# A change to a kernel

A Trainium2 kernel in raw Bass. Each change is traced through the code before it is run; then its result is given, and at the end why.

## The inputs

From the reference program:

~~~python
kernel_name = 'mk_xattn_ffn_d4_seqx_r8_81bec6'
~~~

The reference program's inputs, by name, type and shape:

~~~text
x: float32 [32, 128, 128]
ctx_1024: float32 [32, 128, 128]
fside_Bx16_0: float32 [32, 16]
mask_BxS2_if0: int32 [32, 128]
L0_xattn_w_q: float32 [128, 128]
L0_xattn_b_q: float32 [128]
L0_xattn_w_k: float32 [128, 128]
L0_xattn_b_k: float32 [128]
L0_xattn_w_v: float32 [128, 128]
L0_xattn_b_v: float32 [128]
L0_xattn_w_out: float32 [128, 128]
L0_xattn_b_out: float32 [128]
L0_ffn_w_freq_real: float32 [128, 128]
L0_ffn_w_freq_imag: float32 [128, 128]
L0_ffn_bias: float32 [128]
L1_xattn_Wk: float32 [128, 128]
L1_xattn_bk: float32 [128]
L1_xattn_Wv: float32 [128, 128]
L1_xattn_bv: float32 [128]
L1_xattn_Wq: float32 [128, 128]
L1_xattn_bq: float32 [128]
L1_xattn_Woff: float32 [80, 128]
L1_xattn_boff: float32 [80]
L1_xattn_Wo: float32 [128, 128]
L1_xattn_bo: float32 [128]
L1_ffn_gate_w: float32 [8, 128]
L1_ffn_w_up: float32 [8, 384, 128]
L1_ffn_w_down: float32 [8, 128, 192]
L1_ffn_sg_gate: float32 [192, 128]
L1_ffn_sg_up: float32 [192, 128]
L1_ffn_sg_down: float32 [128, 192]
L2_xattn_ln1_w: float32 [128]
L2_xattn_ln1_b: float32 [128]
L2_xattn_ln2_w: float32 [128]
L2_xattn_ln2_b: float32 [128]
L2_xattn_Wq: float32 [128, 1024]
L2_xattn_Wkv: float32 [128, 2048]
L2_xattn_Wout: float32 [1024, 128]
L2_ffn_router_w: float32 [128, 8]
L2_ffn_router_b: float32 [8]
L2_ffn_w1: float32 [8, 128, 1024]
L2_ffn_w2: float32 [8, 512, 128]
L3_xattn_Wq: float32 [128, 128]
L3_xattn_bq: float32 [128]
L3_xattn_Wk: float32 [128, 128]
L3_xattn_bk: float32 [128]
L3_ffn_gate_w: float32 [64, 128]
L3_ffn_gate_bias: float32 [64]
L3_ffn_Wg: float32 [64, 88, 128]
L3_ffn_Wu: float32 [64, 88, 128]
L3_ffn_Wd: float32 [64, 128, 88]
L3_ffn_Sg: float32 [176, 128]
L3_ffn_Su: float32 [176, 128]
L3_ffn_Sd: float32 [128, 176]
~~~

## The kernel

This version passes the check below. Parts that the changes do not touch are left out, as marked.

~~~python
from contextlib import ExitStack
import numpy as np
import concourse.bass as bass
from concourse import mybir
F32 = mybir.dt.float32
BF16 = mybir.dt.bfloat16
I32 = mybir.dt.int32
U16 = mybir.dt.uint16
U32 = mybir.dt.uint32
ALU = mybir.AluOpType
ACT = mybir.ActivationFunctionType
X = mybir.AxisListType.X
ds = bass.ds
P = 128
B = 32
GB = 4
G = B // GB
GT = GB * P
# ... lines 19 to 21 left out
H = 16
ROW = P + 2
# ... lines 24 to 26 left out
    def __init__(self, sem, per, earlier=0):
        self.sem, self.per, self.credit = sem, per, per + 1 + earlier
    def at(self, g, n):
        return g * self.per + (self.credit + n)
# ... lines 31 to 33 left out
    def link(self, ins):
        self.n += 1
        ins.then_inc(self.sig.sem, 1)
        self.eng.wait_ge(self.sig.sem, self.sig.at(self.g, self.n))
# ... lines 38 to 48 left out
def more(g, b):
    return not isinstance(g, int) or g * GB + b < B
# ... lines 51 to 53 left out
    def link(self, ins):
        self.n += 1
        ins.then_inc(self.sig.sem, 1)
        self.eng.wait_ge(self.sig.sem, self.sig.at(0, self.n))
# ... lines 58 to 62 left out
    def take(self, n, dt=F32):
        words = n if dt == F32 else (n + 1) // 2
        assert self.used + words <= self.words, (self.used, words, self.words)
        at = self.words - self.used - words if self.from_end else self.used
        v = self.tensor[:, at:at + words]
        self.used += words
        return v if dt == F32 else v.bitcast(dt)
# ... lines 70 to 73 left out
        self.psum = ctx.enter_context(nc.psum_tensor("psum", [P, 8 * 512], F32))
        self.bank = [self.psum[:, i * 512:(i + 1) * 512] for i in range(8)]
# ... lines 76 to 90 left out
    def shared_counter(self, name, per, loops, credit=CREDIT):
        if name not in self.shared_sems:
            self.shared_sems[name] = [self.sem(name), 0]
            if credit:
                self.credits.append(Counter(self.shared_sems[name][0], credit - 1))
        entry = self.shared_sems[name]
        c = Counter(entry[0], per)
        c.credit = credit + entry[1]
        entry[1] += per * loops
        return c
def layernorm(core, src, start, dst_natural=None, dst_t=None, t_scale=None, t_bias=None, keep=None):
# ... lines 102 to 155 left out
    def pe(t):
        for s, value in start:
            t.wait_ge(s, value)
        with t.Fori(0, G) as g:
            for half in range(2):
                t.wait_ge(copied.sem, copied.at(g, half - 1))
                for b in (2 * half, 2 * half + 1):
                    xn_here = xn_done if keep is None else ring
                    t.wait_ge(xn_here.sem, xn_here.at(g, b + 1))
                    ins = nc.tensor.transpose(core.bank[half][:, b % 2 * P:(b % 2 + 1) * P],
                                              xn[:, b * P:(b + 1) * P], core.ident)
                ins.then_inc(turned.sem, 1)
    def act(a):
        with a.Fori(0, G) as g:
            for half in range(2):
                a.wait_ge(turned.sem, turned.at(g, half + 1))
                out = dst_t[:, ds(g * GT + half * 2 * P, 2 * P)]
                if t_scale is None:
                    ins = nc.scalar.activation(out, core.bank[half][:, 0:2 * P], ACT.Copy)
                else:
                    ins = nc.scalar.activation(out, core.bank[half][:, 0:2 * P], ACT.Identity,
                                               bias=t_bias, scale=t_scale)
# ... lines 178 to 181 left out
def stage_attention0(core, arena, start):
    nc, d, bank = core.nc, core.dram, core.bank
    DH, QUADS = P // H, H // GB
    SCALE = 1.0 / DH ** 0.5
    xnT, ctxT, x = core.xnT, core.ctxT, core.x
    w = arena.take(4 * P)
    wq, wk, wv, wo = (w[:, i * P:(i + 1) * P] for i in range(4))
    bqk = arena.take(2)
    qT, kT = arena.take(GT), arena.take(GT)
# ... lines 191 to 203 stand in the diff
    proj = core.shared_counter("att_proj", GB, G)
    qkv = core.shared_counter("att_qkv", 3 * GB, G)
    ct = core.shared_counter("att_ct", GB, G)
    qm_p = core.shared_counter("att_qm_p", GB, G)
    nat = core.shared_counter("att_nat", GB * QUADS, G)
    mx = core.shared_counter("att_mx", GB * QUADS, G)
    nms = core.shared_counter("att_nms", GB, G)
    nmt = core.shared_counter("att_nmt", GB, G)
# ... lines 212 to 221 stand in the diff
    def load(s):
        s.dma_start(w, d["a0_w"]).then_inc(w_in, 16)
        s.dma_start(bqk, d["a0_bqk"]).then_inc(w_in, 16)
        s.dma_start(core.bias_all, d["bias_rows"]).then_inc(w_in, 16)
# ... lines 226 to 232 stand in the diff
        def prepare(g, b):
            if not more(g, b):
                return
            p.wait_ge(proj.sem, proj.at(g, b - GB + 1))
            nc.gpsimd.tensor_copy(cT[:, b % GB * P:(b % GB + 1) * P], ctxT[:, ds((g * GB + b) * P, P)]) \
                .then_inc(ct.sem, 1)
            p.wait_ge(qkv.sem, qkv.at(g, 3 * b + 1))
            p.wait_ge(st.sem, st.at(g, (b - GB + 1) * QUADS))
            nc.gpsimd.tensor_tensor(
                qm[b % GB].rearrange("p (r q) -> p r q", r=4),
                qT[:, b % GB * P:(b % GB + 1) * P].unsqueeze(1).to_broadcast([P, 4, P]),
                row_mask.unsqueeze(2).to_broadcast([P, 4, P]), ALU.mult).then_inc(qm_p.sem, 1)
# ... lines 245 to 247 left out
    def dve(v):
# ... lines 249 to 251 left out
        def row_max(g, b):
            n = nm[:, b % 2 * H:b % 2 * H + H]
            v.wait_ge(nat.sem, nat.at(g, (b + 1) * QUADS))
            for t in range(QUADS):
                nc.vector.tensor_reduce(n[:, t * 4:t * 4 + 4], bank[t][:, :].rearrange("p (h k) -> p h k", h=4),
                                        X, ALU.max, negate=True).then_inc(mx.sem, 1)
        def split_max(g, b, c):
            n = nm[:, b % 2 * H:b % 2 * H + H]
            v.wait_ge(nmt.sem, nmt.at(g, b - 1))
            v.wait_ge(mx.sem, mx.at(g, (b + 1) * QUADS))
            parts = nm2[b % 2].rearrange("p (j s h) -> p j s h", s=2, h=H)
            every = n.unsqueeze(1).to_broadcast([P, 4, H])
# ... lines 264 to 281 stand in the diff
            if b:
                normalise(g, b - 1, c)
            if more(g, b + 1):
                split_max(g, b + 1, c)
            if b:
                update(g, b - 1)
        c = Chain(v, chain, 0)
        row_max(0, 0)
# ... lines 290 to 293 left out
        update(G - 1, GB - 1)
    def pe(t):
        fns["pe"](t)
        t.wait_ge(w_in, 80)
        t.wait_ge(ln_sem, ln_n)
        def rows(j):
            return slice(j * 32, (j + 1) * 32)
        def natural(g, b):
# ... lines 302 to 309 stand in the diff
                                           kT[rows(j), b % GB * P:(b % GB + 1) * P], start=True, stop=True)
                    if r == 3:
                        ins.then_inc(nat.sem, 1)
        def turn_max(g, b):
            t.wait_ge(nms.sem, nms.at(g, b + 1))
            t.wait_ge(nmc.sem, nmc.at(g, b))
            if more(g, b + 1):
                t.wait_ge(qkv.sem, qkv.at(g, 3 * (b + 2)))
            nc.tensor.transpose(bank[7][:, 0:P // 2].bitcast(BF16), nm2[b % 2], core.ident_b).then_inc(nmt.sem, 1)
        def turned_scores(g, b, pair):
            t.wait_ge(ex.sem, ex.at(g, b * QUADS + pair * 2))
            quads = (2 * pair, 2 * pair + 1)
            for q in quads:
                nc.tensor.matmul(bank[4 + q % 2], kT[rows(q), b % GB * P:(b % GB + 1) * P], qm[b % GB][rows(q), :],
                                 start=True, stop=False)
            for r in range(4):
                for q in quads:
                    h = q * 4 + r
                    ins = nc.tensor.matmul(bank[4 + q % 2][:, r * P:(r + 1) * P],
                                           core.sel_head[rows(q), h * P:(h + 1) * P], nmT[b % 2][rows(q), :],
# ... lines 330 to 356 stand in the diff
            t.wait_ge(qkv.sem, qkv.at(g, 3 * b))
            at = ds((g * GB + b) * P, P)
            nc.tensor.matmul(bank[7][:, P:2 * P], wq, xnT[:, at], start=True, stop=True)
            nc.tensor.matmul(bank[7][:, 2 * P:3 * P], wk, ctxT[:, at], start=True, stop=True)
            t.wait_ge(ct.sem, ct.at(g, b + 1))
            nc.tensor.matmul(bank[7][:, 3 * P:4 * P], cT[:, b % GB * P:(b % GB + 1) * P], wv, start=True, stop=False)
            nc.tensor.matmul(bank[7][:, 3 * P:4 * P], core.ones_row, core.bias["a0_v"], start=False, stop=True) \
                .then_inc(proj.sem, 1)
        def step(g, b):
            t.wait_ge(nmc.sem, nmc.at(g, b + 1))
            turned_scores(g, b, 0)
# ... lines 368 to 384 stand in the diff
        project(0, 1)
        natural(0, 0)
# ... lines 387 to 400 stand in the diff
            nc.scalar.activation(nmT[b % 2], bank[7][:, 0:P // 2].bitcast(BF16), ACT.Copy).then_inc(nmc.sem, 1)
# ... lines 402 to 413 stand in the diff
            a.wait_ge(proj.sem, proj.at(g, b + 1))
            a.wait_ge(qm_p.sem, qm_p.at(g, b - GB + 1))
            slot = slice(b % GB * P, (b % GB + 1) * P)
# ... lines 417 to 430 stand in the diff
        copy_qkv(0, 1)
# ... lines 432 to 438 stand in the diff
    x, xnT = core.x, core.xnT
    cos, sin, msin = (core.const[n] for n in ("dft_cos", "dft_sin", "dft_msin"))
    w = arena.take(2 * P)
    wr, wi = w[:, 0:P], w[:, P:2 * P]
    ab, m = arena.take(2 * P), arena.take(P)
    xT = arena.take(GT)
    fns, ln_done = layernorm(core, x, start, dst_t=xnT)
    w_in = core.sem("f0_w_in")
    pre, prec = core.sem("f0_pre"), core.sem("f0_prec")
    ct = core.counter("f0_ct", 2)
    yd = core.counter("f0_yd", 2)
    xd = core.counter("f0_xd", 2)
    def load(s):
        s.dma_start(w, d["f0_w"]).then_inc(w_in, 16)
    def pool(p):
        fns["pool"](p)
        p.wait_ge(*ln_done)
        with p.Fori(0, G) as g:
            for half in range(2):
                p.wait_ge(yd.sem, yd.at(g, half - 1))
                nc.gpsimd.tensor_copy(xT[:, half * 2 * P:(half + 1) * 2 * P],
                                      xnT[:, ds(g * GT + half * 2 * P, 2 * P)]).then_inc(ct.sem, 1)
    def pe(t):
# ... lines 462 to 471 left out
        with t.Fori(0, G) as g:
            for half in range(2):
                t.wait_ge(ct.sem, ct.at(g, half + 1))
                t.wait_ge(xd.sem, xd.at(g, half - 1))
                for b in range(2):
                    out = bank[2 + half][:, b * P:(b + 1) * P]
                    nc.tensor.matmul(out, xT[:, (half * 2 + b) * P:(half * 2 + b + 1) * P], m, start=True, stop=False)
                    ins = nc.tensor.matmul(out, core.ones_row, core.bias["ffn0"], start=False, stop=True)
                ins.then_inc(yd.sem, 1)
    def act(a):
        fns["act"](a)
        a.wait_ge(pre, 1)
        nc.scalar.activation(ab, bank[4][:, 0:2 * P], ACT.Copy).then_inc(prec, 1)
        a.wait_ge(pre, 2)
        nc.scalar.activation(m, bank[5][:, 0:P], ACT.Copy, scale=1.0 / P).then_inc(prec, 1)
    def dve(v):
        fns["dve"](v)
        with v.Fori(0, G) as g:
            for half in range(2):
                v.wait_ge(yd.sem, yd.at(g, half + 1))
                xs = x[:, ds(g * GT + half * 2 * P, 2 * P)]
                nc.vector.tensor_tensor(xs, xs, bank[2 + half][:, 0:2 * P], ALU.add).then_inc(xd.sem, 1)
    return dict(load=load, pool=pool, dve=dve, pe=pe, act=act), [(xd.sem, xd.at(G, 0))]
# ... lines 495 to 504 left out
def stage_attention1(core, arena, start):
    nc, d, bank = core.nc, core.dram, core.bank
    x, xnT, ctxT = core.x, core.xnT, core.ctxT
    NK, DH = 5, P // H
    R = H * NK
# ... lines 510 to 513 left out
    SCALE = 0.5 / DH ** 0.5
    w = arena.take(P + R + 2 * P + P)
    wq, woff, wkv, wo = w[:, 0:P], w[:, P:P + R], w[:, P + R:3 * P + R], w[:, 3 * P + R:4 * P + R]
# ... lines 517 to 520 left out
    om, ones, slen, rslen = arena.take(B), arena.take(P), arena.take(B), arena.take(B)
    qpT, qn = arena.take(GT), arena.take(GT)
    cT = arena.take(GT)
    t_, n_, m_, ix, i0, dx = (arena.take(GB * R) for _ in range(6))
    w01 = arena.take(GB * R * 2)
    rows = arena.take(GB * 2 * P, BF16)
    rT = arena.take(2 * 2 * P, BF16)
    kvs = [arena.take(3 * GT, BF16) for _ in range(2)]
    kvr = arena.take(2 * P)
    oh = [arena.take(8 * P, BF16) for _ in range(4)]
    prod = arena.take(2 * R * DH)
    s2, sc, ee, pw, aw = (arena.take(n) for n in (2 * R, R, R, R, 2 * R))
    mxs, sm = arena.take(H), arena.take(H)
    gv = [arena.take(2 * R * DH) for _ in range(2)]
    pv = arena.take(2 * R * DH)
# ... lines 536 to 560 left out
    gat = core.shared_counter("att_av", NO, G)
# ... lines 562 to 567 left out
    cxd = core.shared_counter("att_aot", GB, G)
    cxt = core.shared_counter("att_aoc", GB, G)
    cxc = core.counter("a1_cxc", GB)
    yd = core.shared_counter("att_yd", GB, G)
    xd = core.shared_counter("att_xd", GB, G)
# ... lines 573 to 586 left out
    def pool(p):
        for sem, n in start:
            p.wait_ge(sem, n)
        nc.gpsimd.memset(ones, 1.0).then_inc(set_, 1)
        rv = rows.rearrange("p (c r) -> p c r", r=P)
# ... lines 592 to 600 left out
        def split_kv(g, b):
            p.wait_ge(kvd.sem, kvd.at(g, b + 1))
            k4 = parts(b)
            nc.gpsimd.tensor_tensor(k4[:, 1, 0], kvr, ones[:, 0:1].to_broadcast([P, 2 * P]), ALU.mult).then_inc(kvl.sem, 1)
# ... lines 605 to 624 left out
    def pe(t):
# ... lines 626 to 629 left out
        nc.tensor.matmul(bank[7][:, 0:B], ones, om, start=True, stop=True).then_inc(lens, 1)
        t.wait_ge(lens, 2)
        t.wait_ge(*ln_done)
        def project_q(g, b):
            nc.tensor.matmul(bank[6], wq, xnT[:, ds((g * GB + b) * P, GT)], start=True, stop=True).then_inc(qpj.sem, 1)
        def offsets(g, b):
            t.wait_ge(qpc.sem, qpc.at(g, b // GB + 1))
            for i in range(GB):
                out = bank[6][:, i * R:(i + 1) * R]
                nc.tensor.matmul(out, qpT[:, i * P:(i + 1) * P], woff, start=True, stop=False)
                ins = nc.tensor.matmul(out, core.ones_row, core.bias["a1_off"], start=False, stop=True)
            ins.then_inc(off.sem, 1)
        def turn_q(g, b):
            t.wait_ge(qpc.sem, qpc.at(g, b // GB + 1))
            for i in (b % GB, b % GB + 1):
                ins = nc.tensor.transpose(bank[6][:, i * P:(i + 1) * P], qpT[:, i * P:(i + 1) * P], core.ident)
            ins.then_inc(qtn.sem, 1)
        def project_kv(g, b):
# ... lines 648 to 650 left out
            nc.tensor.matmul(out, core.ones_row, core.bias["a1_kv"], start=False, stop=True).then_inc(kvp.sem, 1)
        def turn_rows(g, b):
            t.wait_ge(idx.sem, idx.at(g, b // GB + 1))
            for i in range(2):
                at = (b % GB * 2 + i) * P
                ins = nc.tensor.transpose(bank[7].bitcast(BF16)[:, (4 + i) * P:(5 + i) * P], rows[:, at:at + P],
# ... lines 657 to 669 left out
        def sample(g, n):
# ... lines 671 to 678 left out
            for j in range(8):
                h = m % 2 * 8 + j
                for s in range(3):
                    ins = nc.tensor.matmul(sampled[c % 2][:, h * 4 * DH:(h + 1) * 4 * DH],
                                           oh[n % 4][:, j * P:(j + 1) * P],
                                           k5[:, s, :, :, h * DH:(h + 1) * DH], start=s == 0, stop=s == 2)
            ins.then_inc(gat.sem, 1)
        def turn_ctx(g, b):
            t.wait_ge(cxd.sem, cxd.at(g, b + 1))
            nc.tensor.transpose(bank[7][:, 0:P], cx, core.ident).then_inc(cxt.sem, 1)
        def project_out(g, b):
            t.wait_ge(cxc.sem, cxc.at(g, b + 1))
            nc.tensor.matmul(bank[7][:, P:2 * P], cxT, wo, start=True, stop=False)
            nc.tensor.matmul(bank[7][:, P:2 * P], core.ones_row, core.bias["a1_out"], start=False, stop=True) \
                .then_inc(yd.sem, 1)
        def step(g, b):
            if not more(g, b):
                t.wait_ge(xd.sem, xd.at(g, b - 2))
                turn_ctx(g, b - 2)
                project_out(g, b - 2)
                return
            for m in range(OCTS):
# ... lines 701 to 710 left out
                if m == 3 and b >= 2:
                    project_out(g, b - 2)
# ... lines 713 to 718 left out
                if m == 5 and more(g, b + 1):
                    t.wait_ge(xd.sem, xd.at(g, b - 1))
# ... lines 721 to 735 left out
    def act(a):
# ... lines 737 to 739 left out
        def copy_q(g, b):
            a.wait_ge(qpj.sem, qpj.at(g, b // GB + 1))
            nc.scalar.activation(qpT, bank[6], ACT.Identity, bias=bq).then_inc(qpc.sem, 1)
        def copy_qn(g, b):
# ... lines 744 to 746 left out
            nc.scalar.activation(qn[:, at], bank[6][:, at], ACT.Copy).then_inc(qnc.sem, 1)
        def copy_rows(g, b):
            a.wait_ge(rtt.sem, rtt.at(g, b + 1))
            nc.scalar.activation(rT[:, b % 2 * 2 * P:(b % 2 + 1) * 2 * P], bank[7].bitcast(BF16)[:, 4 * P:6 * P],
                                 ACT.Copy).then_inc(rtc.sem, 1)
        def high_part(g, b):
            a.wait_ge(kvp.sem, kvp.at(g, b + 1))
            a.wait_ge(gat.sem, gat.at(g, (b - 1) * OCTS))
            nc.scalar.activation(parts(b)[:, 0, 0], bank[6][:, 0:2 * P], ACT.Copy).then_inc(kvh.sem, 1)
# ... lines 756 to 759 left out
        def copy_values(g, b, k):
# ... lines 761 to 763 left out
            nc.scalar.activation(gv[b % 2][:, k * 2 * P:(k + 1) * 2 * P].rearrange("p (i h e) -> p i h e", i=2, h=H),
                                 sampled[c % 2].rearrange("p (h i v e) -> p i h v e", h=H, i=2, v=2)[:, :, :, 1, :],
                                 ACT.Copy).then_inc(gc.sem, 1)
        def exps(g, b):
            a.wait_ge(scd.sem, scd.at(g, b + 1))
            nc.scalar.activation(ee, sc, ACT.Exp, scale=SCALE).then_inc(exd.sem, 1)
        def copy_ctx(g, b):
            a.wait_ge(cxt.sem, cxt.at(g, b + 1))
            a.wait_ge(yd.sem, yd.at(g, b))
            nc.scalar.activation(cxT, bank[7][:, 0:P], ACT.Copy).then_inc(cxc.sem, 1)
# ... lines 774 to 806 left out
    def dve(v):
# ... lines 808 to 814 left out
        nc.vector.reciprocal(rslen, slen).then_inc(lens, 1)
        v.wait_ge(lens, 3)
        v3 = lambda a: a.rearrange("p (b r) -> p b r", b=GB)
        rv = rows.rearrange("p (c r) -> p c r", r=P)
# ... lines 819 to 821 left out
        def spread(row, g, b):
            return row[:, ds(g * GB + b, GB)].unsqueeze(2).to_broadcast([P, GB, R])
        def wrap_turns(g, b, c):
            v.wait_ge(off.sem, off.at(g, b // GB + 1))
            nc.vector.tensor_tensor(v3(t_), v3(bank[6][:, 0:GB * R]),
                                    ref.unsqueeze(1).to_broadcast([P, GB, R]), ALU.add).then_inc(offr.sem, 1)
            v.wait_ge(offr.sem, offr.at(g, b // GB + 1))
            c.link(nc.vector.tensor_tensor(t_, t_, token.to_broadcast([P, GB * R]), ALU.add))
# ... lines 830 to 866 left out
        def key_products(g, b, k):
# ... lines 868 to 873 left out
            nc.vector.tensor_tensor(prod[:, k * 2 * P:(k + 1) * 2 * P].rearrange("p (i h e) -> p i h e", i=2, h=H), g4,
                                    q4.unsqueeze(1).to_broadcast([P, 2, H, DH]), ALU.mult).then_inc(kp.sem, 1)
        def scores(g, b, ch):
            at = b % GB * 2 * R
            v.wait_ge(kp.sem, kp.at(g, (b + 1) * NK))
            ch.link(nc.vector.tensor_reduce(s2, prod.rearrange("p (r e) -> p r e", e=DH), X, ALU.add))
# ... lines 880 to 884 left out
            nc.vector.tensor_tensor(s3, s3, mxs.unsqueeze(1).to_broadcast([P, NK, H]), ALU.subtract) \
                .then_inc(scd.sem, 1)
        def weights(g, b, ch):
            v.wait_ge(exd.sem, exd.at(g, b + 1))
            ch.link(nc.vector.tensor_reduce(sm, ee.rearrange("p (k h) -> p h k", h=H), X, ALU.add))
            ch.link(nc.vector.reciprocal(sm, sm))
            ch.link(nc.vector.scalar_tensor_tensor(by_head(pw), by_head(ee), 0.5,
                                                   sm.unsqueeze(1).to_broadcast([P, NK, H]), ALU.mult, ALU.mult))
            at = b % GB * 2 * R
            nc.vector.tensor_tensor(aw.rearrange("p (k i h) -> p k i h", i=2, h=H),
                                    w01[:, at:at + 2 * R].rearrange("p (k i h) -> p k i h", i=2, h=H),
                                    by_head(pw).unsqueeze(2).to_broadcast([P, NK, 2, H]), ALU.mult) \
                .then_inc(awd.sem, 1)
        def weigh_values(g, b):
            v.wait_ge(awd.sem, awd.at(g, b + 1))
            v.wait_ge(gc.sem, gc.at(g, (b + 1) * NK))
            nc.vector.tensor_tensor(pv.rearrange("p (r e) -> p r e", e=DH),
                                    gv[b % 2].rearrange("p (r e) -> p r e", e=DH),
                                    aw.unsqueeze(2).to_broadcast([P, 2 * R, DH]), ALU.mult).then_inc(vpd.sem, 1)
        def sum_values(g, b):
            v.wait_ge(vpd.sem, vpd.at(g, b + 1))
            v.wait_ge(cxt.sem, cxt.at(g, b))
            nc.vector.tensor_reduce(cx.rearrange("p (h e) -> p h e", h=H),
                                    pv.rearrange("p (r h e) -> p h e r", h=H, e=DH), X, ALU.add).then_inc(cxd.sem, 1)
        def update(g, b):
            v.wait_ge(yd.sem, yd.at(g, b + 1))
            xs = x[:, ds((g * GB + b) * P, P)]
            nc.vector.tensor_tensor(xs, xs, bank[7][:, P:2 * P], ALU.add).then_inc(xd.sem, 1)
        def step(g, b, c):
# ... lines 914 to 916 left out
            if not more(g, b):
                if more(g, b - 1):
                    weights(g, b - 1, c)
# ... lines 920 to 927 left out
            if b:
                weights(g, b - 1, c)
# ... lines 930 to 964 left out
    return dict(load=load, sp=sp, pool=pool, dve=dve, pe=pe, act=act), [(xd.sem, xd.at(G, 0))]
def stage_attention2(core, arena, start):
    nc, d, bank = core.nc, core.dram, core.bank
    x, xnT = core.x, core.xnT
    DH = 64
    TILES = H * DH // P
    QUADS = H // 4
    SCALE = DH ** -0.5
    E1 = DH + 1
    w = arena.take(4 * TILES * P)
    wq, wk, wv, wo = (w[:, i * TILES * P:(i + 1) * TILES * P] for i in range(4))
# ... lines 976 to 978 left out
    qT = arena.take(TILES * GT)
    kT2 = arena.take(2 * TILES * GT).rearrange("p (s n) -> p s n", s=2)
    cT = arena.take(GT)
    vaug = arena.take(GB * H * E1).rearrange("p (b h e) -> p b h e", b=GB, h=H)
    nm = arena.take(2 * H)
    nm2 = [arena.take(P, BF16) for _ in range(2)]
    nmT = [arena.take(P, BF16) for _ in range(2)]
    pT = [arena.take(GT) for _ in range(2)]
    rsum = arena.take(2 * 4)
    ao, aoT = [arena.take(H * DH) for _ in range(2)], arena.take(H * DH)
    turned = (bank[6], bank[1])
    def columns(t, b):
        return slice(t * GT + b % GB * P, t * GT + (b % GB + 1) * P)
# ... lines 992 to 1001 left out
    mx = core.shared_counter("att_mx", GB * QUADS, G)
# ... lines 1003 to 1006 left out
    ex = core.shared_counter("att_ex", GB * QUADS, G)
    av = core.shared_counter("att_av", GB * QUADS, G)
    aon = core.shared_counter("att_aon", GB * QUADS, G)
    aot = core.shared_counter("att_aot", GB * 2, G)
    aoc = core.shared_counter("att_aoc", GB * 2, G)
    yd = core.shared_counter("att_yd", GB, G)
    xd = core.shared_counter("att_xd", GB, G)
# ... lines 1014 to 1019 left out
    def pool(p):
        for sem, n in start:
            p.wait_ge(sem, n)
        nc.gpsimd.memset(vaug[:, :, :, DH:E1], 1.0).then_inc(set_, 1)
# ... lines 1024 to 1033 left out
    def dve(v):
# ... lines 1035 to 1039 left out
        def scale_q(g, b, half):
            v.wait_ge(pj.sem, pj.at(g, 6 * b + half + 1))
            for i in range(4):
                t = half * 4 + i
                col = (g * GB + b) * TILES + t
                at = t * GT + b % GB * P
# ... lines 1046 to 1048 left out
        def row_max(g, b, q):
            n = nm[:, b % 2 * H:b % 2 * H + H]
            v.wait_ge(nat.sem, nat.at(g, b * QUADS + q + 1))
            nc.vector.tensor_reduce(n[:, q * 4:q * 4 + 4], bank[0].rearrange("p (h k) -> p h k", h=4),
                                    X, ALU.max, negate=True).then_inc(mx.sem, 1)
        def split_max(g, b, c):
            n = nm[:, b % 2 * H:b % 2 * H + H]
            v.wait_ge(nmt.sem, nmt.at(g, b - 1))
            v.wait_ge(mx.sem, mx.at(g, (b + 1) * QUADS))
# ... lines 1058 to 1060 left out
        def normalise(g, b, q, c):
            n = b * QUADS + q
            v.wait_ge(av.sem, av.at(g, n + 1))
            o = bank[4 + q % 2][:, 0:4 * E1].rearrange("p (h e) -> p h e", h=4)
            r = rsum[:, q % 2 * 4:q % 2 * 4 + 4]
            c.link(nc.vector.reciprocal(r, o[:, :, DH]))
            if q == 0:
                v.wait_ge(aot.sem, aot.at(g, 2 * (b - 1)))
            out = ao[b % 2][:, q * 4 * DH:(q + 1) * 4 * DH].rearrange("p (h e) -> p h e", h=4)
            nc.vector.tensor_tensor(out, o[:, :, 0:DH], r.unsqueeze(2).to_broadcast([P, 4, DH]), ALU.mult) \
                .then_inc(aon.sem, 1)
        def update(g, b):
            v.wait_ge(yd.sem, yd.at(g, b + 1))
            xs = x[:, ds((g * GB + b) * P, P)]
            nc.vector.tensor_tensor(xs, xs, bank[7][:, 2 * P:3 * P], ALU.add).then_inc(xd.sem, 1)
# ... lines 1076 to 1098 left out
    def pe(t):
# ... lines 1100 to 1102 left out
        def natural(g, b, q):
            if q == 0:
                t.wait_ge(kvc.sem, kvc.at(g, 4 * b + 4))
            t.wait_ge(mx.sem, mx.at(g, b * QUADS + q))
# ... lines 1107 to 1111 left out
        def turn_max(g, b):
            t.wait_ge(nms.sem, nms.at(g, b + 1))
            t.wait_ge(nmc.sem, nmc.at(g, b))
            t.wait_ge(xd.sem, xd.at(g, b - 1))
            nc.tensor.transpose(bank[7][:, 0:P // 2].bitcast(BF16), nm2[b % 2], core.ident_b).then_inc(nmt.sem, 1)
        def project(g, b, k):
            if k < 2:
                t.wait_ge(aoc.sem, aoc.at(g, 2 * (b - 4) + 1 + k))
# ... lines 1120 to 1135 left out
        def turn_out(g, b, half):
            if half == 0:
                t.wait_ge(aon.sem, aon.at(g, (b + 1) * QUADS))
            t.wait_ge(kvc.sem, kvc.at(g, 4 * (b + 3) + 3 + half) if more(g, b + 3) else kvc.at(G, 0))
            t.wait_ge(aoc.sem, aoc.at(g, 2 * b - 1 + half))
            for i in range(4):
                k = half * 4 + i
                ins = nc.tensor.transpose(turned[half][:, i * P:(i + 1) * P], ao[b % 2][:, k * P:(k + 1) * P], core.ident)
            ins.then_inc(aot.sem, 1)
        def project_out(g, b):
            t.wait_ge(aoc.sem, aoc.at(g, 2 * b + 2))
            t.wait_ge(nmc.sem, nmc.at(g, b + 2) if more(g, b + 1) else nmc.at(G, 0))
            t.wait_ge(xd.sem, xd.at(g, b))
            for k in range(TILES):
                ins = nc.tensor.matmul(bank[7][:, 2 * P:3 * P], aoT[:, k * P:(k + 1) * P], wo[:, k * P:(k + 1) * P],
                                       start=k == 0, stop=k == TILES - 1)
            ins.then_inc(yd.sem, 1)
        def av_quad(g, b, q):
            n = b * QUADS + q
            t.wait_ge(ex.sem, ex.at(g, n + 1))
            t.wait_ge(aon.sem, aon.at(g, n - 1))
# ... lines 1157 to 1159 left out
            ins.then_inc(av.sem, 1)
        def step(g, b):
            t.wait_ge(nmc.sem, nmc.at(g, b + 1))
            for q in range(QUADS):
                n = b * QUADS + q
                t.wait_ge(ex.sem, ex.at(g, n - 1))
# ... lines 1166 to 1201 left out
    def act(a):
# ... lines 1203 to 1205 left out
        def copy_max(g, b):
            a.wait_ge(nmt.sem, nmt.at(g, b + 1))
            a.wait_ge(st.sem, st.at(g, (b - 1) * QUADS))
            nc.scalar.activation(nmT[b % 2], bank[7][:, 0:P // 2].bitcast(BF16), ACT.Copy).then_inc(nmc.sem, 1)
        def copy_k(g, b, half):
            a.wait_ge(pj.sem, pj.at(g, 6 * b + half + 3))
            for s in range(2):
                rows = slice(s * DH, (s + 1) * DH)
# ... lines 1214 to 1216 left out
        def copy_v(g, b, half):
            a.wait_ge(pj.sem, pj.at(g, 6 * b + half + 5))
            nc.scalar.activation(vaug[:, b % GB, half * H // 2:(half + 1) * H // 2, 0:DH],
                                 turned[half].rearrange("p (h e) -> p h e", e=DH), ACT.Copy).then_inc(kvc.sem, 1)
        def copy_ao(g, b, half):
            a.wait_ge(aot.sem, aot.at(g, 2 * b + half + 1))
            a.wait_ge(yd.sem, yd.at(g, b))
            nc.scalar.activation(aoT[:, half * GT:(half + 1) * GT], turned[half], ACT.Copy).then_inc(aoc.sem, 1)
        def step(g, b):
            for q in range(QUADS):
                n = b * QUADS + q
                a.wait_ge(st.sem, st.at(g, n + 1))
                a.wait_ge(av.sem, av.at(g, n - 1))
                nc.scalar.activation(pT[q % 2], bank[2 + q % 2], ACT.Exp, scale=SCALE).then_inc(ex.sem, 1)
# ... lines 1231 to 1248 left out
    return dict(load=load, pool=pool, dve=dve, pe=pe, act=act), [(xd.sem, xd.at(G, 0))]
def attention3(core, arena, start):
    nc, d, bank = core.nc, core.dram, core.bank
# ... lines 1252 to 1255 left out
    qT, kT, pT = arena.take(GT), arena.take(GT), arena.take(GT)
    nm, rsum = arena.take(GB), arena.take(GB)
# ... lines 1258 to 1267 left out
    ex = core.shared_counter("att_ex", 1, G)
    av = core.shared_counter("att_av", 2, G)
    xd = core.shared_counter("att_xd", 2, G)
# ... lines 1271 to 1277 left out
        for sem, n in start:
# ... lines 1279 to 1287 left out
    def pe_scores(t, g):
        t.wait_ge(pc.sem, pc.at(g, 0))
        nc.tensor.matmul(bank[0], w[:, 0:P], xnT[:, ds(g * GT, GT)], start=True, stop=True).then_inc(pj.sem, 1)
# ... lines 1291 to 1298 left out
    def pe_values(t, g):
# ... lines 1300 to 1310 left out
        t.wait_ge(ex.sem, ex.at(g, 1))
        for pair in range(2):
            t.wait_ge(xd.sem, xd.at(g, pair - 1))
# ... lines 1314 to 1317 left out
            ins.then_inc(av.sem, 1)
# ... lines 1319 to 1321 left out
    def act_scores(a, g):
        a.wait_ge(st.sem, st.at(g, 0))
        for i, dst in enumerate((qT, kT)):
            a.wait_ge(pj.sem, pj.at(g, i + 1))
            nc.scalar.activation(dst, bank[i], ACT.Identity, bias=bqk[:, i:i + 1]).then_inc(pc.sem, 1)
    def act_values(a, g):
        a.wait_ge(nmt.sem, nmt.at(g, 1))
        nc.scalar.activation(nmT, bank[3].bitcast(BF16)[:, 0:GT], ACT.Copy).then_inc(nmc.sem, 1)
        a.wait_ge(st.sem, st.at(g, 1))
        a.wait_ge(av.sem, av.at(g, 0))
        nc.scalar.activation(pT, bank[4], ACT.Exp).then_inc(ex.sem, 1)
# ... lines 1333 to 1342 left out
    def dve_values(v, g):
        c = Chain(v, chain, g, 2)
        for pair in range(2):
            v.wait_ge(av.sem, av.at(g, pair + 1))
            o = bank[5 + pair][:, 0:2 * C1].rearrange("p (b e) -> p b e", b=2)
            c.link(nc.vector.reciprocal(rsum[:, pair * 2:pair * 2 + 2], o[:, :, P]))
            for i in range(2):
                b = pair * 2 + i
                xs = x[:, ds((g * GB + b) * P, P)]
                ins = nc.vector.scalar_tensor_tensor(xs, o[:, i, 0:P], rsum[:, b:b + 1], xs, ALU.mult, ALU.add)
            ins.then_inc(xd.sem, 1)
# ... lines 1354 to 1359 left out
        self.core, self.e, self.steps = core, experts, steps
# ... lines 1361 to 1389 left out
class Top2Softmax(Router):
# ... lines 1391 to 1414 left out
    def act(self, a, g):
# ... lines 1416 to 1419 left out
        nc.scalar.activation(w[:, self.group:2 * self.group], dm, ACT.Sigmoid, scale=-1.0).then_inc(self.answered.sem, 1)
class Top1Softmax(Router):
# ... lines 1422 to 1443 left out
    def act(self, a, g):
        a.wait_ge(self.asked.sem, self.asked.at(g, 1))
        self.core.nc.scalar.activation(self.tmp, self.tmp, ACT.Exp).then_inc(self.answered.sem, 1)
# ... lines 1447 to 1449 left out
        self.bias, self.reset8 = arena.take(64), arena.take(self.group * 8)
# ... lines 1451 to 1492 left out
def stage_experts(tag, make_router, experts, top_k, shared, width, rows, quads, router_bias=None, before=None, group=GB):
    TILES = -(-(B * P * top_k + experts * (P - 1)) // P)
    TILES = -(-TILES // (4 * quads)) * 4 * quads
    tiles = width // rows
    PER = 4 // tiles
    S = 4 // PER
# ... lines 1499 to 1502 left out
    RING = {8: 4, 6: 3, 10: 5}[quads]
# ... lines 1504 to 1508 left out
    def stage(core, arena, start):
        nc, d, bank = core.nc, core.dram, core.bank
# ... lines 1511 to 1535 left out
        xs = [rows_area[:, i * 4 * ROW:(i + 1) * 4 * ROW] for i in range(RING)]
# ... lines 1537 to 1570 left out
        if shared:
# ... lines 1572 to 1574 left out
            yd = over("yd", shared, G)
            xd = over("xd", shared, G)
# ... lines 1577 to 1614 left out
        def load(s):
# ... lines 1616 to 1623 left out
            if own_scores:
                s.dma_start(router.bias, d[f"{tag}_bias"]).then_inc(w_in, 16)
# ... lines 1626 to 1629 left out
        def sp(s):
            s.dma_start(sorted_x[PAD_AT:PAD_AT + P, :], d[f"{tag}_pad"]).then_inc(pads_in, 16)
            s.dma_start(up, d[f"{tag}_up"]).then_inc(experts_in, 16)
            if not before:
                s.dma_start(down[0:rows], d[f"{tag}_down"]).then_inc(experts_in, 16)
            if before:
                s.wait_ge(ready.sem, ready.at(G, 0))
                s.dma_start(down[0:rows], d[f"{tag}_down"]).then_inc(experts_in, 16)
# ... lines 1638 to 1715 left out
        def pe(t):
# ... lines 1717 to 1719 left out
            def shared_part(g, u):
                for k in range(2):
# ... lines 1722 to 1724 left out
                    nc.tensor.matmul(bank[u % 2 * 2 + k][0:rows, :], up[:, col:col + rows],
                                     xnT[:, ds(g * GT, GT)], start=True, stop=True).then_inc(ud.sem, 1)
            def shared_output(g, e):
                t.wait_ge(hd.sem, hd.at(g, (e + 1) * tiles))
                t.wait_ge(xd.sem, xd.at(g, e - 1))
                for b in range(GB):
                    for k in range(tiles):
                        hk = h[e % 2 * tiles + k]
                        part = (experts + e) * tiles + k
# ... lines 1734 to 1736 left out
                ins.then_inc(yd.sem, 1)
# ... lines 1738 to 1850 left out
            if shared:
                t.wait_ge(xd.sem, xd.at(G, 0))
# ... lines 1853 to 1855 left out
        def act(a):
            if before:
                first["act"](a)
            def score(g):
                a.wait_ge(tr.sem, tr.at(g, 1))
                nc.scalar.activation(xT, turned, ACT.Copy).then_inc(ct.sem, 1)
                if shared:
                    a.wait_ge(ct.sem, ct.at(g, 1))
                    nc.scalar.activation(xnT[:, ds(g * (group * P), group * P)], xT, ACT.Copy).then_inc(xnd.sem, 1)
# ... lines 1865 to 1869 left out
            def stage_rows(g, first_of_all=False):
                for i in range(2):
# ... lines 1872 to 1874 left out
                    nc.scalar.activation(
                        staged[i].rearrange("p (b k d) -> p b k d", b=HALF, k=top_k)[:, :, :, 0:P],
                        xn[:, i * HALF * P:(i + 1) * HALF * P].rearrange("p (b d) -> p b d", d=P).unsqueeze(2)
                        .to_broadcast([P, HALF, top_k, P]), ACT.Copy).then_inc(xl[i].sem, 1)
# ... lines 1879 to 1900 left out
            def copy_x(g, q):
                a.wait_ge(xt.sem, xt.at(g, q + 1))
                a.wait_ge(gu.sem, gu.at(g, (q - 1) * S))
                nc.scalar.activation(xTs[q % 2], bank[0], ACT.Copy).then_inc(xc.sem, 1)
            def silu(g, u):
                a.wait_ge(gu.sem, gu.at(g, u + 1))
                a.wait_ge(hn.sem, hn.at(g, u - 1))
                gate, _, out = unit_views(u, sgs[u % 2])
# ... lines 1909 to 1940 left out
        def dve(v):
# ... lines 1942 to 1973 left out
            def shared_hidden(g, u):
# ... lines 1975 to 1977 left out
                v.wait_ge(yd.sem, yd.at(g, e - 1))
                nc.vector.tensor_tensor(h[e % 2 * tiles + k][0:rows], sg[u % 2][0:rows],
                                        bank[u % 2 * 2 + 1][0:rows, :], ALU.mult).then_inc(hd.sem, 1)
            def add_shared(g, e):
                v.wait_ge(yd.sem, yd.at(g, e + 1))
                v.wait_ge(xd.sem, xd.at(g, e))
                xs_ = x[:, ds(g * GT, GT)]
                nc.vector.tensor_tensor(xs_, xs_, bank[4 + e % 2], ALU.add).then_inc(xd.sem, 1)
# ... lines 1986 to 2072 left out
            if shared:
# ... lines 2074 to 2079 left out
                v.wait_ge(xd.sem, xd.at(G, 0))
# ... lines 2081 to 2086 left out
            def hidden(g, u):
# ... lines 2088 to 2090 left out
                _, upper, sg_ = unit_views(u, sgs[u % 2])
                _, _, out = unit_views(u, hs[u % 2])
                nc.vector.tensor_tensor(out, sg_, upper, ALU.mult).then_inc(hn.sem, 1)
            def step(g, u, first=False, last=False):
                v.wait_ge(ht.sem, ht.at(g, u + 1))
                v.wait_ge(dn.sem, dn.at(g, u - 1))
                nc.vector.tensor_copy(hTs[u % 2][0:rows], bank[6 + u % 2][0:rows, :]).then_inc(hc.sem, 1)
# ... lines 2098 to 2122 left out
BIAS_ROWS = {"a0_v": P, "a0_out": P, "ffn0": P, "a1_kv": 2 * P, "a1_off": 80, "a1_out": P, "router2": 8}
CONSTS = {"ident": P, "ones_row": P, "ones_row_cut": P, "head_mask": H, "neg_half": B,
          "dft_cos": P, "dft_sin": P, "dft_msin": P}
def build(nc, d, out, last_stage):
    with ExitStack() as ctx:
        core = Core(nc, ctx, d)
        core.x = core.sb("x", B * P)
        core.ctxT = core.sb("ctxT", B * P)
        core.xnT = core.sb("xnT", B * P)
        core.ln_stat, core.ln_moments = core.sb("ln_stat", 6 * B)[:, :], core.sb("ln_moments", 4 * B)
        core.ln_rstd, core.ln_xn = core.sb("ln_rstd", B)[:, :], core.sb("ln_xn", GT)
        consts = core.sb("consts", sum(CONSTS.values()))
        at = 0
# ... lines 2136 to 2138 left out
        core.held = core.sem("held")
        core.ident, core.ones_row = core.const["ident"], core.const["ones_row"]
        core.head_mask, core.neg_half = core.const["head_mask"], core.const["neg_half"]
        bias = core.sb("bias_rows", sum(BIAS_ROWS.values()))
        core.bias, at = {}, 0
# ... lines 2144 to 2147 left out
        core.bias_all, core.bf16_all = bias[:, :], cb[:, :]
        core.ident_b, core.sel_head = cb[:, 0:P], cb[:, P:P + H * P]
        core.earlier_b, core.ones_b = cb[:, P + H * P:2 * P + H * P], cb[:, 2 * P + H * P:3 * P + H * P]
# ... lines 2151 to 2161 left out
        def _(s):
# ... lines 2163 to 2179 left out
        def _(t):
# ... lines 2181 to 2183 left out
        def _(a):
# ... lines 2185 to 2187 left out
        def _(v):
# ... lines 2189 to 2191 left out
        def _(p):
# ... lines 2193 to 2213 left out
    earlier = (k[:, None] < k[None, :]).astype(np.float32)
# ... lines 2215 to 2225 left out
def lay_out(a):
    rows = np.zeros((P, sum(BIAS_ROWS.values())), np.float32)
# ... lines 2228 to 2230 left out
    rows[0] = np.concatenate([v for n in BIAS_ROWS for v in parts[n]])
# ... lines 2232 to 2300 left out
~~~

## The check

Each version is built for the chip and then run in the instruction-level simulator with its race detector on. The run must end, and the outputs must be finite and agree with the reference within bounds. A version can fail by a data race, a semaphore race, a deadlock, NaN or inf, wrong values, a read of memory that it has not written, or a refusal by the build. The simulator fills memory that was never written with NaN and refuses most reads of bytes that still belong to an earlier tile.

## Change 1, to the kernel above

~~~diff
--- before.py
+++ after.py
@@ -191,13 +191,14 @@
     qm = [arena.take(GT) for _ in range(GB)]
     row_mask = arena.take(4)
     cT = arena.take(GB * P)
-    vaug = arena.take(GB * H * (DH + 1)).rearrange("p (b h e) -> p b h e", b=GB, h=H)
+    vm = arena.take(GB * H * 40)
+    ones = arena.take(P)
     nm = arena.take(2 * H)
     nm2 = [arena.take(P, BF16) for _ in range(2)]
     nmT = [arena.take(P, BF16) for _ in range(2)]
-    pT = [arena.take(GT) for _ in range(QUADS)]
-    rsum = arena.take(2 * H)
-    ao, aoT = arena.take(2 * P), arena.take(2 * P)
+    pT = [arena.take(GT) for _ in range(2 * QUADS)]
+    rsum = arena.take(P)
+    aoT = arena.take(P)
     w_in = core.sem("a0_w_in")
     ones_set, masks_set = core.sem("a0_ones_set"), core.sem("a0_masks_set")
     fns, (ln_sem, ln_n) = layernorm(core, x, start, dst_t=xnT)
@@ -212,10 +213,8 @@
     nmc = core.shared_counter("att_nmc", GB, G)
     st = core.shared_counter("att_st", GB * QUADS, G)
     ex = core.shared_counter("att_ex", GB * QUADS, G)
-    av = core.shared_counter("att_av", GB * QUADS, G)
+    av = core.shared_counter("att_av", GB, G)
     aon = core.shared_counter("att_aon", GB, G)
-    aot = core.shared_counter("att_aot", GB, G)
-    aoc = core.shared_counter("att_aoc", GB, G)
     yd = core.shared_counter("att_yd", GB, G)
     xd = core.shared_counter("att_xd", GB, G)
     chain = core.shared_counter("att_chain", 2 * GB, G)
@@ -226,7 +225,11 @@
         s.dma_start(core.bf16_all.bitcast(U16), d["consts_bf16"]).then_inc(w_in, 16)
         s.dma_start(ctxT[:, :], d["ctxT"]).then_inc(w_in, 16)
     def pool(p):
-        nc.gpsimd.memset(vaug[:, :, :, DH:DH + 1], 1.0).then_inc(ones_set, 1)
+        nc.gpsimd.memset(vm, 0.0).then_inc(ones_set, 1)
+        nc.gpsimd.memset(ones, 0.0).then_inc(ones_set, 1)
+        p.wait_ge(ones_set, 2)
+        for r in range(4):
+            nc.gpsimd.memset(ones[:, r * 40:r * 40 + DH], 1.0).then_inc(ones_set, 1)
         fns["pool"](p)
         p.wait_ge(w_in, 80)
         p.wait_ge(masks_set, 1)
@@ -264,18 +267,14 @@
             c.link(nc.vector.tensor_copy(parts[:, :, 0, :], every))
             nc.vector.tensor_tensor(parts[:, :, 1, :], every, parts[:, :, 0, :], ALU.subtract).then_inc(nms.sem, 1)
         def normalise(g, b, c):
-            v.wait_ge(av.sem, av.at(g, (b + 1) * QUADS))
-            o = bank[6][:, 0:H * (DH + 1)].rearrange("p (h e) -> p h e", h=H)
-            r = rsum[:, b % 2 * H:b % 2 * H + H]
-            c.link(nc.vector.reciprocal(r, o[:, :, DH]))
-            v.wait_ge(aot.sem, aot.at(g, b - 1))
-            nc.vector.tensor_tensor(ao[:, b % 2 * P:(b % 2 + 1) * P].rearrange("p (h e) -> p h e", h=H),
-                                    o[:, :, 0:DH], r.unsqueeze(2).to_broadcast([P, H, DH]), ALU.mult) \
-                .then_inc(aon.sem, 1)
+            v.wait_ge(av.sem, av.at(g, b + 1))
+            c.link(nc.vector.reciprocal(rsum, bank[6][:, P:2 * P]))
+            v.wait_ge(yd.sem, yd.at(g, b))
+            nc.vector.tensor_tensor(aoT, bank[6][:, 0:P], rsum, ALU.mult).then_inc(aon.sem, 1)
         def update(g, b):
             v.wait_ge(yd.sem, yd.at(g, b + 1))
             xs = x[:, ds((g * GB + b) * P, P)]
-            nc.vector.tensor_tensor(xs, xs, bank[1][:, 0:P], ALU.add).then_inc(xd.sem, 1)
+            nc.vector.tensor_tensor(xs, xs, bank[6][:, 2 * P:3 * P], ALU.add).then_inc(xd.sem, 1)
         def step(g, b, c):
             if more(g, b + 1):
                 row_max(g, b + 1)
@@ -302,8 +301,6 @@
             t.wait_ge(qm_p.sem, qm_p.at(g, b + 1))
             t.wait_ge(qkv.sem, qkv.at(g, 3 * b + 3))
             t.wait_ge(mx.sem, mx.at(g, b * QUADS))
-            t.wait_ge(aoc.sem, aoc.at(g, b - 2))
-            t.wait_ge(xd.sem, xd.at(g, b - 2))
             for r in range(4):
                 for j in range(QUADS):
                     ins = nc.tensor.matmul(bank[j][:, r * P:(r + 1) * P], qm[b % GB][rows(j), r * P:(r + 1) * P],
@@ -330,27 +327,23 @@
                                            start=False, stop=r == 3)
                     if r == 3:
                         ins.then_inc(st.sem, 1)
-        def weigh(g, b, q):
-            t.wait_ge(ex.sem, ex.at(g, b * QUADS + q + 1))
-            if q == 0:
-                t.wait_ge(aon.sem, aon.at(g, b))
-            for r in range(4):
-                h = q * 4 + r
-                ins = nc.tensor.matmul(bank[6][:, h * (DH + 1):(h + 1) * (DH + 1)], pT[q][:, r * P:(r + 1) * P],
-                                       vaug[:, b % GB, h, :], start=True, stop=True)
+        def weigh(g, b):
+            t.wait_ge(ex.sem, ex.at(g, (b + 1) * QUADS))
+            t.wait_ge(ones_set, 6)
+            t.wait_ge(aon.sem, aon.at(g, b))
+            t.wait_ge(xd.sem, xd.at(g, b))
+            for part in range(2):
+                for r in range(4):
+                    for q in range(QUADS):
+                        weights = ones[:, r * 32:(r + 1) * 32] if part else \
+                            vm[:, (b % GB * QUADS + q) * 160 + r * 32:(b % GB * QUADS + q) * 160 + (r + 1) * 32]
+                        ins = nc.tensor.matmul(bank[6][rows(q), part * P:(part + 1) * P], weights,
+                                               pT[b % 2 * QUADS + q][:, r * P:(r + 1) * P], start=r == 0, stop=r == 3)
             ins.then_inc(av.sem, 1)
-        def turn_out(g, b):
+        def project_out(g, b):
             t.wait_ge(aon.sem, aon.at(g, b + 1))
-            if more(g, b + 2):
-                t.wait_ge(mx.sem, mx.at(g, (b + 2) * QUADS + 1))
-            nc.tensor.transpose(bank[0][:, 0:P], ao[:, b % 2 * P:(b % 2 + 1) * P], core.ident).then_inc(aot.sem, 1)
-        def project_out(g, b):
-            t.wait_ge(aoc.sem, aoc.at(g, b + 1))
-            t.wait_ge(xd.sem, xd.at(g, b))
-            if more(g, b + 2):
-                t.wait_ge(mx.sem, mx.at(g, (b + 2) * QUADS + 2))
-            nc.tensor.matmul(bank[1][:, 0:P], aoT[:, b % 2 * P:(b % 2 + 1) * P], wo, start=True, stop=False)
-            nc.tensor.matmul(bank[1][:, 0:P], core.ones_row, core.bias["a0_out"], start=False, stop=True) \
+            nc.tensor.matmul(bank[6][:, 2 * P:3 * P], aoT, wo, start=True, stop=False)
+            nc.tensor.matmul(bank[6][:, 2 * P:3 * P], core.ones_row, core.bias["a0_out"], start=False, stop=True) \
                 .then_inc(yd.sem, 1)
         def project(g, b):
             t.wait_ge(nmc.sem, nmc.at(g, b - 1))
@@ -368,17 +361,12 @@
             if more(g, b + 1):
                 natural(g, b + 1)
             if b:
-                for q in range(2, QUADS):
-                    weigh(g, b - 1, q)
+                weigh(g, b - 1)
             if more(g, b + 2):
                 project(g, b + 2)
             turned_scores(g, b, 1)
-            if b:
-                turn_out(g, b - 1)
-            weigh(g, b, 0)
             if more(g, b + 1):
                 turn_max(g, b + 1)
-            weigh(g, b, 1)
             if b:
                 project_out(g, b - 1)
         project(0, 0)
@@ -387,14 +375,12 @@
         turn_max(0, 0)
         step(0, 0)
         run_sequences(t, step)
-        for q in range(2, QUADS):
-            weigh(G - 1, GB - 1, q)
-        turn_out(G - 1, GB - 1)
+        weigh(G - 1, GB - 1)
         project_out(G - 1, GB - 1)
     def act(a):
         fns["act"](a)
         a.wait_ge(w_in, 80)
-        a.wait_ge(ones_set, 1)
+        a.wait_ge(ones_set, 6)
         def copy_max(g, b):
             a.wait_ge(nmt.sem, nmt.at(g, b + 1))
             a.wait_ge(st.sem, st.at(g, (b - 1) * QUADS))
@@ -402,12 +388,8 @@
         def exps(g, b, pair):
             a.wait_ge(st.sem, st.at(g, b * QUADS + 2 * pair + 2))
             for q in (2 * pair, 2 * pair + 1):
-                a.wait_ge(av.sem, av.at(g, (b - 1) * QUADS + q + 1))
-                nc.scalar.activation(pT[q], bank[4 + q % 2], ACT.Exp, scale=SCALE).then_inc(ex.sem, 1)
-        def copy_ao(g, b):
-            a.wait_ge(aot.sem, aot.at(g, b + 1))
-            a.wait_ge(yd.sem, yd.at(g, b - 1))
-            nc.scalar.activation(aoT[:, b % 2 * P:(b % 2 + 1) * P], bank[0][:, 0:P], ACT.Copy).then_inc(aoc.sem, 1)
+                a.wait_ge(av.sem, av.at(g, b - 1))
+                nc.scalar.activation(pT[b % 2 * QUADS + q], bank[4 + q % 2], ACT.Exp, scale=SCALE).then_inc(ex.sem, 1)
         def copy_qkv(g, b):
             if not more(g, b):
                 return
@@ -417,14 +399,12 @@
             nc.scalar.activation(qT[:, slot], bank[7][:, P:2 * P], ACT.Identity, bias=bqk[:, 0:1]).then_inc(qkv.sem, 1)
             nc.scalar.activation(kT[:, slot], bank[7][:, 2 * P:3 * P], ACT.Identity, bias=bqk[:, 1:2]) \
                 .then_inc(qkv.sem, 1)
-            nc.scalar.activation(vaug[:, b % GB, :, 0:DH], bank[7][:, 3 * P:4 * P].rearrange("p (h e) -> p h e", h=H),
-                                 ACT.Copy).then_inc(qkv.sem, 1)
+            out = vm[:, b % GB * H * 40:(b % GB + 1) * H * 40].rearrange("p (h n) -> p h n", n=40)[:, :, 0:DH]
+            nc.scalar.activation(out, bank[7][:, 3 * P:4 * P].rearrange("p (h e) -> p h e", h=H), ACT.Copy).then_inc(qkv.sem, 1)
         def step(g, b):
             exps(g, b, 0)
             copy_qkv(g, b + 2)
             exps(g, b, 1)
-            if b:
-                copy_ao(g, b - 1)
             if more(g, b + 1):
                 copy_max(g, b + 1)
         copy_qkv(0, 0)
@@ -432,7 +412,6 @@
         copy_max(0, 0)
         step(0, 0)
         run_sequences(a, step)
-        copy_ao(G - 1, GB - 1)
     return dict(load=load, pool=pool, dve=dve, pe=pe, act=act), [(xd.sem, xd.at(G, 0))]
 def stage_fourier_ffn(core, arena, start):
     nc, d, bank = core.nc, core.dram, core.bank
~~~

### Trace

1. Diff, in order.
   - Arena: `vaug`, `ao` and the four-slot `pT` give way to `vm` (2560 words), `ones` (128), eight `pT`, `rsum` (128) and one `aoT` (128).
   - Counters: `att_av` goes from 16 to 4 per group. `att_aot` and `att_aoc` are dropped from this stage.
   - Pool: six memsets on `ones_set`.
   - DVE: `normalise` reads bank 6 columns 0:256 and writes `aoT`; `update` reads bank 6 columns 256:384.
   - PE: `natural` loses two waits, `weigh` runs once per sequence with column tiles, `turn_out` goes, and `project_out` writes bank 6.
   - ACT: `exps` uses double `pT` slots, `copy_ao` goes, V is copied into `vm`, and the wait becomes `ones_set` 6.

2. Space. Removed words: 576 + 2048 + 32 + 512 = 3168. Added: 2560 + 128 + 4096 + 128 + 128 = 7040. The stage now takes 512 + 2 + 1024 + 2048 + 4 + 512 + 32 + 128 + 128 + 7040 = 11430 words. `stage_attention1` takes over 15000 by its printed lines, and the Fourier stage 1152. Attention0 plus Fourier is 12582, below attention1 plus Fourier, which is at least 16384 by the printed lines. The arena's size is not printed, but passing stages need more.

3. Does the padded layout put each head in its own rows? Head r of a quad starts at 40r and the slice is 32r to 32r+31, so V lands at offset 8r. For r=3, data 120..127 lies in slice 96..127, offset 24. Head r-1 ends at 40r-33, below 32r for r≤3; head r+1 starts at 40r+40, past the slice. Output partition is 32q + 8r + e = 8h + e. The other columns are zero by `memset(vm, 0.0)`, and the V copy writes only `[:, :, 0:DH]`, so the zeros persist. `ones` has the same pattern within 128 columns: the last memset is 120:128.

4. Accumulation bits. In `weigh` r is outer and q inner, so four groups are open in bank 6 at once, each with `start=r == 0`. Would the start of q=1 clear q=0's bits? Outputs are `bank[6][rows(q), ...]`, one 32-partition quadrant each. The Trainium skill's PSUM page states that the clear covers the bank times the quadrants written, and that groups in different quadrants of one bank are independent. Part 1's starts clear part 0's bits only after part 0 has received r=3; data stay. `project_out` starts later still, and nothing then accumulates on columns 0:256.

5. Operand legality. The stationary slice is [128, 32] and the moving one [128, 128]; outputs begin at partitions 0, 32, 64 and 96, which the Trainium skill's TensorE page lists as column tile positions. All use all rows, so no two row tiles write bank 6. `reciprocal` has one PSUM input; the multiply has one PSUM and one SBUF input.

6. Pool memsets. `vm` and `ones` raise `ones_set` to 2, then `p.wait_ge(ones_set, 2)` orders the four overlapping writes in `ones`. Only two increments precede that wait, so no other can meet it. PE and ACT wait for 6, the total of all.

7. `pT` reuse. For b=0 and b=1 the waits `av.at(g, b - 1)` are covered by credit and the slots are 0..3 and 4..7. At b=2 slots 0..3 are rewritten after count 1, which is `weigh(0)`. At b=4 slots 0..3 wait for count 3, `weigh(2)`. The next group's b=0 reader uses slot 0, matching the b=4 writer. `weigh(b)` waits `ex` at 4(b+1), all four quads.

8. `vm` reuse. `copy_qkv(g, b + 2)` writes slot (b+2)%4, last read by `weigh(b-2)`. It stands after `exps(b,0)` on ACT, which waited `av` count b-1, exactly `weigh(b-2)`. Ordered. The following `weigh` needs `ex` increments that come after that copy in ACT's FIFO, and `natural` has waited `qkv` 3b+3 for the same sequence.

9. Bank 6 traffic. `weigh(b)` waits `aon.at(g, b)` and `xd.at(g, b)`: normalise(b-1) and update(b-1) finished. `normalise(b)` reads after `av` b+1. `project_out(b)` writes after `aon` b+1, and the multiply that increments it follows the linked reciprocal. `update(b)` reads after `yd` b+1. No two engines meet in the bank.

10. `aoT` and `rsum` are single now. `aoT` of b is written after `v.wait_ge(yd.sem, yd.at(g, b))`, so `project_out(b-1)` has read it. `rsum` of b is rewritten after `av` b+1, whose `weigh` waited `aon` b, the multiply of b-1. The reciprocal-to-multiply read is closed by `c.link`. Links per step remain two (one in `split_max`, one here), matching `2 * GB`.

11. Removed waits. `natural` lost `aoc` and `xd`, which guarded banks 0 and 1 against `copy_ao` and `update`. Neither touches those banks now. The remaining `mx.at(g, b * QUADS)` covers `row_max` of b-1, the only reader. The `mx` waits of `turn_out` and `project_out` guarded the same banks and are moot. `copy_ao`'s `yd` wait went with `copy_ao`.

12. Deadlock, middle step b.
   - PE: scores(b,0), natural(b+1), weigh(b-1), project(b+2), scores(b,1), turn_max(b+1), project_out(b-1).
   - DVE: row_max(b+1), normalise(b-1), split_max(b+1), update(b-1).
   - ACT: exps(b,0), copy_qkv(b+2), exps(b,1), copy_max(b+1).
   
   weigh(b-1) needs ex of b-1 (previous ACT step), aon of b-2 and xd of b-2, supplied after project_out(b-2), which ended PE step b-1. turn_max(b+1) needs split_max(b+1), behind normalise(b-1), which needs weigh(b-1), earlier on PE. project_out(b-1) needs normalise(b-1); update(b-1) then follows. No cycle. Start: step 0 skips `weigh` and `project_out`. End: `weigh(G-1, GB-1)` and `project_out` feed the last update; DVE's last normalise is presumably in lines 290-293, untouched.

13. Shared counts. `av` gets one increment per sequence, 32 in all, equal to 4·8, so attention1's base agrees. `aot` and `aoc` are now first named by attention1, which passes no different credit. Where `core.credits` is paid is left out, but the mechanism is by name and not tied to this stage.

14. Values. Columns 128:256 hold each head's key sum repeated on its eight partitions, so `aoT` is the normalised context transposed, and `matmul(aoT, wo)` gives queries by output channels. This matches the old transpose path.

15. Weighing. No fault follows from the printed lines. The riskiest access is bank 6, shared by four interleaved quadrant groups and the output projection; `xd.at(g, b)` with `aon.at(g, b)` in `weigh` and the quadrant-wise clear close it. Residual doubt lies in the builder's acceptance of 32-column fp32 tiles and in the unseen credit code. A pass is forecast.

Verdict before the run: it passes the check (chance of passing: 85 in 100).

### Result

The version passed the check. It also gave the right result on a Trainium2 chip.

## Why change 1 passed

A near version failed with a data race:

~~~text
PsumBankConflict: PSUM bank conflict (core 0): PE WRITE(psum) and the earlier DVE READ(psum) both use PSUM bank 6, partitions 0-31, and nothing orders them: the earlier instruction is DVE instruction #93 and engine PE is only synchronized with DVE instructions through #92.
Prior Instruction I-18580 : DVE TensorTensor out=[dt.float32@x_set:R[DVE_tmp_18585][[4096, 128], [1, 128]]] in=[dt.float32@x_set:R[DVE_tmp_18585][[4096, 128], [1, 128]], dt.float32@psum_set+3328:[[4096, 128], [1, 128]]] op=AluOpType.add  update:S[att_xd]++1
[cut]
~~~

From that version to this one:

~~~diff
--- before.py
+++ after.py
@@ -332,5 +332,5 @@
             t.wait_ge(ones_set, 6)
             t.wait_ge(aon.sem, aon.at(g, b))
-            t.wait_ge(xd.sem, xd.at(g, b - 1))
+            t.wait_ge(xd.sem, xd.at(g, b))
             for part in range(2):
                 for r in range(4):
~~~

The easiest place to break is bank 6. It now holds the context, the key sums and the output projection, where `update` used to read `bank[1][:, 0:P]`. On DVE, `update(g, b - 1)` comes after both `normalise(g, b - 1, c)` and `split_max(g, b + 1, c)`. So neither `aon` nor `nms` proves that `update` has read columns 256 to 383. In `weigh`, `t.wait_ge(xd.sem, xd.at(g, b))` requires b updates in the group, that is, update(b-1) finished, before PE writes bank 6 again.

The near version waited for `xd.at(g, b - 1)`, one update short. Its message names the pair. The DVE read has `psum_set+3328`, which is 6·512 + 256, adds into x and increments `att_xd`: this is `update`. The PE write is on partitions 0-31 of the same bank, likely the first `weigh` matmul. PE was synchronized only through #92, likely the last subtract of `split_max`, which `turn_max` awaits. The columns differ, but by the Trainium skill's PSUM page a collision goes by bank and 32-partition quadrant, not by address.

Inside the bank, the four interleaved groups each keep to one quadrant through `bank[6][rows(q), ...]`. The same page limits a start's clearing of bits to the bank's written quadrants, so no group loses its partial sum.

The trace in hindsight. The forecast was right. Step 9 decided it: `weigh` waits for the multiply and the update of b-1, the latter being exactly the wait that the near version lacked. Step 4 rightly closed the accumulation bits.

Step 12 is false in part: "aon of b-2 and xd of b-2, supplied after project_out(b-2)". Only xd is; `project_out` itself waits for `aon.at(g, b + 1)`, so aon of b-2 comes before it. The absence of a cycle stands.

The sums 3168, 7040, 11430 and, over the printed lines, 16384 recount correctly. Step 2's pairing of stages and arena size, step 12's last normalise and step 13's credit payment rested on left-out lines. The result settles the space, the deadlock question and the acceptance of 32-column fp32 tiles, the last on the chip too.

To carry over. When a kernel's results move into a PSUM bank shared with another product, check that the bank's next writer waits for the last reader of every column range in it, counting that reader's increments exactly; a wait on an earlier instruction of the same reading engine does not cover it.
